# A change to a kernel

A Trainium2 kernel in Tile for eight cores. Each change is traced through the code before it is run; then its result is given, and at the end why.

## The inputs

From the reference program:

~~~python
kernel_name = 'mk_adaln_d2_jaxref_r8_0a9a56'
~~~

The reference program's inputs, by name, type and shape, before any split over the cores:

~~~text
L0_attn_x: bfloat16 [4, 512, 128]
L0_attn_Wqkv: bfloat16 [384, 128]
L0_attn_Wout: bfloat16 [128, 128]
L0_attn_bout: bfloat16 [128]
L0_ffn_rms_w: bfloat16 [128]
L0_ffn_gate_w: bfloat16 [8, 128]
L0_ffn_W1: bfloat16 [8, 128, 512]
L0_ffn_b1: bfloat16 [8, 512]
L0_ffn_W2: bfloat16 [8, 512, 128]
L0_ffn_b2: bfloat16 [8, 128]
L0_c: bfloat16 [4, 128]
L0_wmod: bfloat16 [128, 768]
L1_attn_past_states: bfloat16 [2, 1, 256, 128]
L1_attn_Wq: bfloat16 [128, 128]
L1_attn_bq: bfloat16 [128]
L1_attn_Wk: bfloat16 [128, 128]
L1_attn_bk: bfloat16 [128]
L1_attn_Wv: bfloat16 [128, 128]
L1_attn_bv: bfloat16 [128]
L1_attn_Wo: bfloat16 [128, 128]
L1_attn_bo: bfloat16 [128]
L1_attn_Wrq: bfloat16 [128, 128]
L1_attn_brq: bfloat16 [128]
L1_attn_Wrk: bfloat16 [128, 128]
L1_attn_brk: bfloat16 [128]
L1_attn_Wrv: bfloat16 [128, 128]
L1_attn_brv: bfloat16 [128]
L1_attn_Wg: bfloat16 [256, 128]
L1_attn_bg: bfloat16 [128]
L1_ffn_Wg: bfloat16 [128, 8]
L1_ffn_W1: bfloat16 [8, 128, 512]
L1_ffn_W3: bfloat16 [8, 128, 512]
L1_ffn_W2: bfloat16 [8, 512, 128]
L1_c: bfloat16 [4, 128]
L1_wmod: bfloat16 [128, 768]
~~~

## The kernel

This version passes the check below. Parts that the changes do not touch are left out, as marked.

~~~python
import contextlib
import numpy as np
import concourse.bass as bass
import concourse.tile as tile
from concourse import mybir
from concourse.libnrt import (
    PhysicalAddress,
    get_dma_mask_from_physical,
    logical_to_physical_core_id,
)
F32 = mybir.dt.float32
BF = mybir.dt.bfloat16
FH = mybir.dt.float16
ALU = mybir.AluOpType
ACTF = mybir.ActivationFunctionType
AX = mybir.AxisListType
SCALE = 8.0 ** -0.5
NEG = -1.0e30
def input_shard_spec():
    b = ("core_a", "core_b")
    return {
        "L0_attn_x": (b, None, None),
        "L0_c": (b, None),
        "L1_c": (b, None),
    }
# ... lines 26 to 29 left out
    def add(name, a):
        nonlocal off
        a = np.asarray(a, np.float32)
        cols[name] = (off, a.shape[1])
        parts.append(a)
        off += a.shape[1]
# ... lines 36 to 53 left out
def kernel(tc, ins, outs):
    nc = tc.nc
    out = outs[0]
    V, S, G, T = nc.vector, nc.scalar, nc.gpsimd, nc.tensor
    common, cols, percore = _tables()
    groups = [list(range(8))]
    NCOM = common.shape[1]
    com_d = nc.inline_tensor(common, name="com_tab")
    per_d = nc.inline_tensor(percore, name="per_tab")
    pid = nc.partition_id()
    par = pid % 2
    st = contextlib.ExitStack()
    with st:
        wp = st.enter_context(tc.sbuf_pool(name="w", bufs=1))
        sp = st.enter_context(tc.sbuf_pool(name="s", bufs=2))
# ... lines 69 to 72 left out
        def bmx():
            return pmx.tile([128, 512], F32, name="mx")
        def bex():
            return pex.tile([128, 512], F32, name="ex")
        def misc(dt=F32):
            return pm.tile([128, 512 if dt == F32 else 1024], dt, name="misc")
        x0 = ins["L0_attn_x"]
        SY = nc.sync
        def load(name, shape, ap, eng=None, dt=BF):
            t = wp.tile(shape, dt, name=name)
            (eng or SY).dma_start(out=t[:], in_=ap)
            return t
        def col(name, v, eng=None):
            return load(name, [128, 1], v.rearrange("(d o) -> d o", o=1), eng)
        xf = load("xf", [128, 4, 128], x0[0].rearrange("(t p) d -> p t d", p=128))
        com = load("com", [128, NCOM], com_d[:, :], S, F32)
# ... lines 89 to 94 left out
        gatew = load("gatew", [8, 128], ins["L0_ffn_gate_w"][:, :])
        bout_bc = load("bout_bc", [128, 128], ins["L0_attn_bout"].rearrange("(o d) -> o d", o=1).to_broadcast([128, 128]))
        rmsw = col("rmsw", ins["L0_ffn_rms_w"])
        past = load("past", [128, 4, 128], ins["L1_attn_past_states"].rearrange("q b (t p) d -> p (q b t) d", p=128))
# ... lines 99 to 108 left out
        b1p = wp.tile([128, 512], BF, name="b1p")
        b2p = wp.tile([128, 1024], BF, name="b2p")
        biasq = wp.tile([128, 2, 512], BF, name="biasq")
        mpl_s, mpl_r, mpad = [], [], []
        for blk in range(2):
            a = wp.tile([128, 4, 4, 32], FH, name=f"mpls{blk}")
            V.memset(a[:], 0.0)
            mpl_s.append(a)
            a = wp.tile([128, 4, 4, 32], FH, name=f"mplr{blk}")
            V.memset(a[:], 0.0)
            mpl_r.append(a)
            a = wp.tile([128, 128], FH, name=f"mpad{blk}")
            V.memset(a[:], 0.0)
            mpad.append(a)
        pts = [wp.tile([128, 512], FH, name=f"pt{i}") for i in range(8)]
        pt_n = [0]
        def next_pt(kind):
            pt_n[0] += 1
            return pts[pt_n[0] % 4 + 4 * kind] if kind < 2 else pts[pt_n[0] % 8]
        va0 = wp.tile([128, 4, 16, 17], FH, name="va0")
        var = wp.tile([128, 4, 16, 17], FH, name="var")
        va1 = wp.tile([128, 4, 16, 17], FH, name="va1")
# ... lines 131 to 133 left out
        mh = wp.tile([128, 8], F32, name="mh")
        G.memset(mh[:], -0.5)
        kz0 = wp.tile([128, 16, 512], FH, name="kz0")
        kzr = wp.tile([128, 16, 512], FH, name="kzr")
        for i in range(4):
            G.memset(kz0[:, 4 * i:4 * i + 4].rearrange("p a b -> p (a b)").bitcast(F32), 0.0)
        zero = wp.tile([128, 1], F32, name="zero")
        V.memset(zero[:], 0.0)
        for i, t in enumerate(pts):
            if i < 4:
                V.memset(t[:].rearrange("p (a k) -> p a k", a=2)[:, :, 0:64], 0.0)
            else:
                V.memset(t[:, 0:64], 0.0)
        w1 = load("w1", [128, 8, 512], ins["L0_ffn_W1"].rearrange("e d f -> d e f"))
        w2 = load("w2", [128, 8, 4, 128], ins["L0_ffn_W2"].rearrange("e (f c) d -> f e c d", c=4))
        SY.dma_start(out=b1p[0:8, :], in_=ins["L0_ffn_b1"][:, :])
        f1 = load("f1", [128, 8, 512], ins["L1_ffn_W1"].rearrange("e d f -> d e f"))
        def tab(name):
            o, n = cols[name]
            return com[:, o:o + n]
        hT1 = wp.tile([128, 2, 2, 128], FH, name="hT1")
        hTp = wp.tile([128, 2, 2, 128], FH, name="hTp")
        every = wp.tile([128, 8, 256], BF, name="every")
        S.activation(every[:].rearrange("p a b -> p (a b)").bitcast(F32), com[:, 0:1].to_broadcast([128, 1024]), ACTF.Copy, scale=0.0)
        cc = st.enter_context(tc.collective(replica_groups=groups, shared_outs=[hTp[:], every[:]], sems=3))
        sem_x = cc.sems[0:2]
        sem_g = cc.sems[2]
        idf = tab("ident")
        idb = wp.tile([128, 128], BF, name="idb")
        V.tensor_copy(idb[:], idf)
        sgq, sgk, aug, iota8, hm = tab("sgq"), tab("sgk"), tab("aug"), tab("iota8"), tab("hm")
        acopy = lambda o, i: S.activation(o, i, ACTF.Copy)
        idh = wp.tile([128, 128], FH, name="idh")
        acopy(idh[:], idf)
        hmb = wp.tile([128, 4, 128], FH, name="hmb")
        acopy(hmb[:], hm.unsqueeze(2).to_broadcast([128, 4, 128]))
        mkb = wp.tile([128, 64], BF, name="mkb")
        mqb = wp.tile([128, 256], BF, name="mqb")
        e0 = wp.tile([128, 128], BF, name="e0")
        def rstd(ms_ap, n, eps, nm):
            r = sp.tile([128, n], F32, name=f"r{n}{nm}")
            v = sp.tile([128, n], F32, name=f"v{n}{nm}")
            V.tensor_scalar(v[:], ms_ap, eps, None, ALU.add)
            G.tensor_tensor(r[:], v[:], mh[:, 0:n], ALU.pow)
            return r
        def stats(aps, nm):
            n = len(aps)
            bs = sp.tile([128, n, 6], F32, name=f"bs{n}{nm}")
            mv = sp.tile([128, n, 2], F32, name=f"mv{n}{nm}")
            for i, a in enumerate(aps):
                V.bn_stats(bs[:, i], a)
                V.bn_aggr(mv[:, i], bs[:, i])
            return mv
        def lnorm(dst_list, aps, nm):
            mv = stats(aps, nm)
            r = rstd(mv[:, :, 1], len(aps), 1e-5, nm)
            if nm == "a":
                G.tensor_scalar(one[:], r[:, 0:1], 0.0, 1.0, ALU.mult, ALU.add)
            for i, a in enumerate(aps):
                V.tensor_scalar(dst_list[i], a, mv[:, i, 0:1], r[:, i:i + 1], ALU.subtract, ALU.mult)
        one = wp.tile([128, 1], F32, name="one")
        zf = wp.tile([128, 4, 128], F32, name="zf")
        lnorm([zf[:, i] for i in range(4)], [xf[:, i] for i in range(4)], "a")
        gcopy = lambda o, i: G.tensor_scalar(o, i, one[:], None, ALU.mult)
        gcopy(mqb[:], per[:, 64:320])
        gcopy(mkb[:], per[:, 0:64])
        gzero = lambda o: gcopy(o, zero[:].to_broadcast([128, o.shape[1]]))
        gzero(b2p[:].bitcast(F32))
        gzero(biasq[:].rearrange("p a b -> p (a b)").bitcast(F32))
        SY.dma_start(out=b2p[0:1, :], in_=ins["L0_ffn_b2"].rearrange("(o e) d -> o (e d)", o=1))
        for i, n in enumerate(("bq", "brq")):
            for r in range(3):
                SY.dma_start(out=biasq[0:1, i].rearrange("p (h z) -> p h z", z=32)[:, :, 8 * r:8 * r + 8],
                             in_=ins["L1_attn_" + n].rearrange("(o h e) -> o h e", o=1, e=8))
        def mods(ct, wm, nm):
            sg = sp.tile([128, 1], F32, name="sg")
            S.activation(sg[:], ct[:], ACTF.Tanh, scale=0.5)
            sc = sp.tile([128, 1], F32, name="sc")
            hc = sp.tile([128, 1], F32, name="hc")
            V.tensor_scalar(hc[:], ct[:], 0.5, None, ALU.mult)
            V.scalar_tensor_tensor(sc[:], sg[:], 1.0, hc[:], ALU.add, ALU.mult)
            s3 = wp.tile([128, 3], BF, name="s3" + nm)
            rs = sp.tile([128, 1], F32, name="rs_")
# ... lines 217 to 224 left out
            mt = wp.tile([128, 6], F32, name="mt" + nm)
# ... lines 226 to 231 left out
            mr = wp.tile([128, 6 - s0, 128], F32, name="mr" + nm)
# ... lines 233 to 236 left out
            def clampg(g, n, neg=-0.25):
                a = sp.tile([128, n], F32, name=f"cga{n}")
                b = sp.tile([128, n], F32, name=f"cgb{n}")
                V.tensor_scalar(b[:], g, neg, None, ALU.min)
                V.scalar_tensor_tensor(a[:], g, 0.25, b[:], ALU.max, ALU.subtract)
                V.scalar_tensor_tensor(a[:], g, 0.0, a[:], ALU.is_ge, ALU.mult)
                V.tensor_tensor(g, a[:], b[:], ALU.add)
# ... lines 244 to 247 left out
            def finish():
                pos = wp.tile([128, 1], F32, name="pos")
                V.tensor_scalar(pos[:], hf[:, 256:257], 0.0, 1.0, ALU.mult, ALU.add)
                neg = wp.tile([128, 1], F32, name="neg")
                V.tensor_scalar(neg[:], pos[:], -0.25, None, ALU.mult)
                V.tensor_scalar(mr[:, 2], mr[:, 2], pos[:], None, ALU.add)
                clampg(mr[:, 0], 128, neg[:])
                clampg(mr[:, 3], 128, neg[:])
            return mt, mr, finish
        mt0, mr0, mods0_end = mods(c0, wmod0, "0")
        def replicate(name, src, eng):
            t = wp.tile([128, 4, 4, 32], BF, name=name)
            G.memset(t[:, :, :, 24:32], 0.0)
            for r in range(3):
                eng(t[:, :, :, 8 * r:8 * r + 8], src.rearrange("p (g j e) -> p g j e", g=4, j=4))
            return t
        def trps(src, n=128):
            ps = misc(BF)
            T.transpose(ps[:, 0:n], src, idb[0:n, 0:n])
            return ps[:, 0:n]
        wq0 = replicate("wq0", trps(wqkv[:, 0]), acopy)
        wk0 = replicate("wk0", trps(wqkv[:, 1]), acopy)
        wv0 = wp.tile([128, 128], BF, name="wv0")
        acopy(wv0[:], trps(wqkv[:, 2]))
        woutT = wp.tile([128, 128], F32, name="woutT")
        acopy(woutT[:], trps(wout[:]))
        gwT = wp.tile([128, 8], F32, name="gwT")
        acopy(gwT[:], trps(gatew[:], 8))
        gcopy(e0[:], tab("e0"))
        e2 = wp.tile([128, 128], BF, name="e2")
# ... lines 278 to 282 left out
        wo1 = wp.tile([128, 128], F32, name="wo1")
        gcopy(wo1[:], wl["Wo"][:])
        wgt = wp.tile([128, 8], F32, name="wgt")
# ... lines 286 to 288 left out
        def ksplit(dst, ps, p):
            n = ps.shape[1]
            t = sp.tile([128, 512], FH, name="kst")
            S.activation(t[:, 0:n], ps, ACTF.Identity, bias=aug[:, p:p + 1])
            V.scalar_tensor_tensor(dst, t[:, 0:n], sgk[:, p:p + 1], ps, ALU.mult, ALU.add)
        def vsplit(va, kb, n, ps):
            v = ps.rearrange("p (k h e) -> p k h e", k=n, h=16)
            for k in range(n):
                S.activation(va[:, kb + k, :, 0:8], v[:, k], ACTF.Copy)
                V.tensor_tensor(va[:, kb + k, :, 8:16], v[:, k], va[:, kb + k, :, 0:8], ALU.subtract)
        def qsplit(ps):
            t = sp.tile([128, 512], FH, name="qst")
            S.activation(t[:], ps, ACTF.Copy)
            q = sp.tile([128, 4, 128], FH, name="qs")
            V.scalar_tensor_tensor(q[:].rearrange("p g q -> p (g q)"), t[:], sgq[:, 0:1], ps, ALU.mult, ALU.add)
            return q
        def qmask(q):
            m = sp.tile([128, 4, 4, 128], FH, name="qm")
            for g in range(2):
                V.tensor_tensor(m[:, g], q[:, g].unsqueeze(1).to_broadcast([128, 4, 128]), hmb[:], ALU.mult)
            for j in range(4):
                S.activation(m[:, 2:4, j], q[:, 2:4], ACTF.Copy, scale=hm[:, j:j + 1])
            return m[:].rearrange("p g j q -> p (g j) q")
        def attn_half(st_, ks, blk):
            qs, qm = st_["q"], st_["qm"]
            mpl = mpl_s[blk]
            cq = sp.tile([128, 4, 128], FH, name="cq")
            st_["cq"] = cq
            mh2 = sp.tile([128, 2, 4, 4], F32, name="mh2")
            for hf_ in range(2):
                for un in range(8):
                    b = bmx()
                    g, j = un // 2, 2 * un % 4
                    for i in range(2):
                        T.matmul(b[:, 256 * i:256 * i + 256], qm[:, 2 * un + i], ks[:, g, 256 * hf_:256 * hf_ + 256], start=True, stop=True)
                    V.tensor_reduce(mh2[:, hf_, g, j:j + 2], b[:].rearrange("p (a t) -> p a t", a=2), AX.X, ALU.max, negate=True)
                    if hf_ and un % 4 == 3:
                        V.tensor_tensor(mpl[:, g - 1:g + 1, :, 24], mh2[:, 0, g - 1:g + 1], mh2[:, 1, g - 1:g + 1], ALU.min)
                        max_rows(mpl, g, cq, qs)
                    yield
        def max_rows(mpl, g, cq, qs):
            mps = misc()
            for i, k in enumerate((g - 1, g)):
                T.matmul(mps[:, i * 128:(i + 1) * 128], mpl[:, k].rearrange("p j z -> p (j z)"), idh[:], start=True, stop=True)
            V.tensor_tensor(cq[:, g - 1:g + 1], mps[:, 0:256].rearrange("p (g q) -> p g q", q=128), qs[:, g - 1:g + 1], ALU.add)
        def attn_max(st_, qa, ka, P, causal, blk):
            qs = st_["q"]
            mpl = (mpl_s if P == 1 else mpl_r)[blk]
            cq = sp.tile([128, 4, 128], FH, name="cq")
            st_["cq"] = cq
            small = causal and blk == 0
            for un in range(8 if small else 16):
                b = bmx()
                if small:
                    for i in range(2):
                        h = 2 * un + i
                        T.matmul(b[:, 256 * i:256 * i + 256], idb[:], mqb[:], start=True, stop=False)
                        T.matmul(b[:, 256 * i:256 * i + 256], qa(h), ka(h)[:, 0:256], start=False, stop=True)
                    h0, n = 2 * un, 2
                else:
                    h0, n = un, 1
                    if causal:
                        T.matmul(b[:, 256:512], idb[:], mqb[:], start=True, stop=False)
                        T.matmul(b[:, 256:512], qa(h0), ka(h0)[:, 256:512], start=False, stop=True)
                        T.matmul(b[:, 0:256], qa(h0), ka(h0)[:, 0:256], start=True, stop=True)
                    else:
                        T.matmul(b[:], qa(h0), ka(h0), start=True, stop=True)
                g, j = h0 // 4, h0 % 4
                if P == 2:
                    V.tensor_reduce(mpl[:, g, j, 24:26], b[:].rearrange("p (q t) -> p q t", q=2), AX.X, ALU.max, negate=True)
                else:
                    V.tensor_reduce(mpl[:, g, j:j + n, 24], b[:].rearrange("p (a t) -> p a t", a=n), AX.X, ALU.max, negate=True)
                if (h0 + n) % 8 == 0:
                    max_rows(mpl, g, cq, qs)
                yield
        def attn_exp(key, st_, kz, va, P, causal, blk):
            cq = st_["cq"]
            t1 = sp.tile([128, 2, 2, 16, 8], F32, name="t1")[:, 0:P]
            small = causal and blk == 0
            kind = (0 if small else 1) if causal else 2
            for p in range(P):
                ot = po.tile([128, 512], F32, name="o")
                o = ot[:, 0:272].rearrange("p (h e) -> p h e", h=16)
                pend = []
                for un in range(8 if small or P == 2 else 16):
                    if small:
                        pcs = [(256 * i + 128 * s, 2 * un + i, 1 - s, 64 * (1 - s)) for i in range(2) for s in range(2)]
                    elif causal:
                        pcs = [(128 * s, un, 3 - s, 64 * (s == 0)) for s in range(4)]
                    elif P == 2:
                        pcs = [(256 * i + 128 * s, 2 * un + i, 2 * p + s, 0) for i in range(2) for s in range(2)]
                    else:
                        pcs = [(128 * s, un, s, 0) for s in range(4)]
                    b = bex()
                    for c_, h, kb, q0 in pcs:
                        diag = causal and kb >= (0 if small else 2)
                        T.matmul(b[:, c_ + q0:c_ + 128], kz[:, h, kb * 128:(kb + 1) * 128], cq[:, h // 4, q0:128], start=True, stop=not diag)
                        if diag:
                            T.matmul(b[:, c_ + q0:c_ + q0 + 64], idb[:], mkb[:], start=False, stop=True)
                    pt = next_pt(kind)
                    if small:
                        v = lambda t: t[:].rearrange("p (a k) -> p a k", a=2)[:, :, 64:256]
                    elif causal:
                        v = lambda t: t[:, 64:512]
                    else:
                        v = lambda t: t[:]
                    S.activation(v(pt), v(b), ACTF.Exp, scale=SCALE)
                    def pv(pcs=pcs, pt=pt):
                        hs_ = [x[1] for x in pcs]
                        for k, (c_, h, kb, q0) in enumerate(pcs):
                            T.matmul(o[:, h], pt[:, c_:c_ + 128], va[:, kb, h], start=(k == 0 or hs_[k - 1] != h),
                                     stop=(k == len(pcs) - 1 or hs_[k + 1] != h))
                    pend.append(pv)
                    if len(pend) > 2:
                        pend.pop(0)()
                    yield
                for f_ in pend:
                    f_()
                rc = sp.tile([128, 16], F32, name="rc")
                V.reciprocal(rc[:], o[:, :, 16])
                V.tensor_tensor(t1[:, p].rearrange("p l h e -> p h l e"), o[:, :, 0:16].rearrange("p h (l e) -> p h l e", l=2),
                                rc[:].unsqueeze(2).unsqueeze(3).to_broadcast([128, 16, 2, 8]), ALU.mult)
                yield
            ps = misc()
            n = 2 * P
            tv = t1.rearrange("p a l h e -> p (a l) (h e)")
            for k in range(n):
                T.matmul(ps[:, 0:128], tv[:, k], idf, start=(k == 0), stop=(k == n - 1))
            st_["c"] = ps[:, 0:128]
            yield
        tp = misc()
        for i in range(4):
            T.transpose(tp[:, i * 128:(i + 1) * 128], zf[:, i], idf)
        hf = wp.tile([128, 512], F32, name="hf")
        hTs = wp.tile([128, 2, 512], FH, name="hTs")
        for c_ in (slice(0, 256), slice(256, 512)):
            S.activation(hTs[:, 0, c_], tp[:, c_], ACTF.Identity, scale=mt0[:, 1:2], bias=mt0[:, 0:1])
            V.tensor_scalar(hf[:, c_], tp[:, c_], mt0[:, 1:2], mt0[:, 0:1], ALU.mult, ALU.add)
            V.tensor_tensor(hTs[:, 1, c_], hf[:, c_], hTs[:, 0, c_], ALU.subtract)
        hq = wp.tile([128, 2, 2, 128], FH, name="hq")
        for l in range(2):
            V.tensor_copy(hq[:, l], hTs[:, l].rearrange("p (b a c) -> p c b a", c=2, b=2)[:, bass.ds(par, 1)].rearrange("p c b a -> p (c b) a"))
        def spread(kz, ks, g0, ng, c0_, n):
            kv = kz[:].rearrange("p (g j) k -> p j g k", j=4)
            for j in range(4):
                r_ = slice(32 * j, 32 * j + 32)
                SY.dma_start(out=kv[r_, j, g0:g0 + ng, c0_:c0_ + n], in_=ks[r_, g0:g0 + ng, c0_:c0_ + n])
        def keys(ks, kz, w, parts, aug_half, bank):
            for g in range(4):
# ... lines 438 to 440 left out
                if aug_half:
                    for p in range(2):
                        ksplit(ks[:, g, 256 * p:256 * p + 256], b[:, 256 * p:256 * p + 256], p)
                else:
                    ksplit(ks[:, g], b[:], 0)
                if g % 2:
                    spread(kz, ks, g - 1, 2, 0, 512)
                yield
        def values(va, kb, w, parts):
            ps = misc()
            for i, pl in enumerate(parts):
                for k, a in enumerate(pl):
                    T.matmul(ps[:, i * 128:(i + 1) * 128], a, w, start=(k == 0), stop=(k == len(pl) - 1))
            vsplit(va, kb, len(parts), ps[:, 0:128 * len(parts)])
        ks0 = wp.tile([128, 4, 512], FH, name="ks0")
        kz1 = kz0
        xb = wp.tile([128, 2, 128], F32, name="xb")
        gab = wp.tile([128, 128], F32, name="gab")
        rmsf = wp.tile([128, 1], F32, name="rmsf")
        def l0_consts():
            mods0_end()
            V.tensor_tensor(woutT[:], woutT[:], mr0[:, 0], ALU.mult)
            V.tensor_tensor(gab[:], mr0[:, 0], bout_bc[:], ALU.mult)
            for blk in range(2):
                V.tensor_tensor(xb[:, blk], xo[:, blk], gab[:], ALU.add)
            V.tensor_copy(rmsf[:], rmsw[:])
        ksr = wp.tile([128, 4, 512], FH, name="ksr")
        prep = {}
        def prep_gen():
            prep["m1"] = mods(c1, wmod1, "1")
            yield
            tp = misc(BF)
            for i in range(4):
                T.transpose(tp[:, i * 128:(i + 1) * 128], past[:, i], idb[:])
            pT = wp.tile([128, 512], BF, name="pT")
# ... lines 476 to 479 left out
            bf = wp.tile([128, 4], F32, name="bf")
            for i, n in enumerate(("bv", "bo", "brv", "bg")):
                V.tensor_copy(bf[:, i:i + 1], bl[n][:])
            bop = wp.tile([128, 1], F32, name="bop")
# ... lines 484 to 486 left out
            bgh = wp.tile([128, 1], F32, name="bgh")
# ... lines 488 to 490 left out
        x1 = wp.tile([128, 2, 128], F32, name="x1")
        x2 = wp.tile([128, 2, 128], F32, name="x2")
        x3 = wp.tile([128, 2, 128], F32, name="x3")
        def bc_mask(m8, pool):
            r = []
            for i in range(2):
                bv = pool()[:].rearrange("p (e q) -> p e q", e=4)
                for e in range(4):
                    T.matmul(bv[:, e], m8[:, 4 * i + e:4 * i + e + 1].to_broadcast([128, 128]), idh[:], start=True, stop=True)
                r.append(bv)
            return r
        def top8(lps):
            lg = lps
            v8 = sp.tile([128, 8], F32, name="v8")
            i8 = sp.tile([128, 8], mybir.dt.uint32, name="i8")
            V.max(v8[:], lg)
            V.max_index(i8[:], v8[:], lg)
            i8f = sp.tile([128, 8], F32, name="i8f")
            V.tensor_copy(i8f[:], i8[:])
            return lg, v8, i8f
        def exchange(blk):
            for arm in tc.SwitchCoreId([mybir.EngineType.Pool], n=512):
                lg = arm.logical
                peer = lg - lg % 8 + ((lg % 8) ^ 1)
                pd = logical_to_physical_core_id(peer, arm.node_id_4, trn_type="TRN2")
                ps_ = logical_to_physical_core_id(lg, arm.node_id_4, trn_type="TRN2")
                pa = PhysicalAddress.from_phys(pd)
                mask = get_dma_mask_from_physical(ps_, pd)
                cc.remote_dma(hTp[:, blk], hT1[:, blk], remote_sem=sem_x[blk], pid=pa.pnc, routing_id=pa.rid, dma_engine_mask=mask)
        def l0_query(st_, blk):
            ps = misc()
            for g in range(4):
                for l in range(2):
                    T.matmul(ps[:, g * 128:(g + 1) * 128], wq0[:, g].rearrange("p j z -> p (j z)"), hq[:, l, blk], start=(l == 0), stop=(l == 1))
            st_["q"] = qsplit(ps[:])
            st_["qm"] = qmask(st_["q"])
        def l0_tail(st_, blk):
            ct = sp.tile([128, 128], F32, name="ct")
# ... lines 529 to 534 left out
            z = sp.tile([128, 128], F32, name="z")
# ... lines 536 to 540 left out
            ms = sp.tile([128, 1], F32, name="ms")
            zq = sp.tile([128, 128], F32, name="zq")
# ... lines 543 to 545 left out
            zh = sp.tile([128, 128], F32, name="zh")
# ... lines 547 to 550 left out
            xn = sp.tile([128, 128], F32, name="xn")
            S.activation(xn[:], tp[:, 0:128], ACTF.Copy, scale=rmsf[:])
            xs = sp.tile([128, 2, 128], FH, name="xs")
# ... lines 554 to 561 left out
            nm = sp.tile([128, 1], F32, name="nm")
            V.tensor_scalar(nm[:], v8[:, 0:1], -1.0, None, ALU.mult)
            ex = sp.tile([128, 8], F32, name="ex")
            se = sp.tile([128, 1], F32, name="se")
            S.activation(ex[:], lg, ACTF.Exp, bias=nm[:], accum_out=se[:])
            rs = sp.tile([128, 1], F32, name="rs")
# ... lines 568 to 570 left out
            mw = sp.tile([128, 8], F32, name="mw")
# ... lines 572 to 576 left out
            mbs = sp.tile([128, 8, 128], FH, name="mbs")
            xm = sp.tile([128, 2, 8, 128], FH, name="xm")
# ... lines 579 to 584 left out
            mT = sp.tile([128, 128], FH, name="mT")
            acopy(mT[:], ps[:, 0:128])
            hp = misc()
            hs = sp.tile([128, 2, 4, 128], FH, name="hs")
            hsv = hs[:].rearrange("p l c q -> p l (c q)")
            th = sp.tile([128, 512], F32, name="th")
            hsf = sp.tile([128, 512], F32, name="hsf")
            def w1_part(fc):
                for e in range(8):
                    for l in range(2):
                        T.matmul(hp[:, fc * 128:(fc + 1) * 128], w1[:, e].rearrange("p (f c) -> p c f", c=4)[:, fc], xm[:, l, e], start=(e == 0 and l == 0), stop=False)
                    if e == 3:
                        yield
                T.matmul(hp[:, fc * 128:(fc + 1) * 128], b1p[:].rearrange("p (f c) -> p c f", c=4)[:, fc], mT[:], start=False, stop=True)
                yield
            def silu_half(k):
                c_ = slice(256 * k, 256 * k + 256)
                S.activation(th[:, c_], hp[:, c_], ACTF.Tanh, scale=0.5)
                V.scalar_tensor_tensor(hsf[:, c_], th[:, c_], 1.0, hp[:, c_], ALU.add, ALU.mult)
                acopy(hsv[:, 0, c_], hsf[:, c_])
                V.tensor_tensor(hsv[:, 1, c_], hsf[:, c_], hsv[:, 0, c_], ALU.subtract)
# ... lines 606 to 613 left out
            for k in range(2):
                for g in range(2):
                    if k == 0:
                        T.matmul(b[g][:], e2[:], b2p[:, 512 * g:512 * g + 512], start=True, stop=False)
                    for l in range(2):
                        for fc in (2 * k, 2 * k + 1):
                            T.matmul(b[g][:].rearrange("p (e d) -> p e d", e=4), hs[:, l, fc], w2[:, 4 * g:4 * g + 4, fc], start=False, stop=(k == 1 and l == 1 and fc == 3))
                        yield
            bv = lambda e: b[e // 4][:, (e % 4) * 128:(e % 4 + 1) * 128]
            acc = [sp.tile([128, 128], F32, name=f"acc{i}") for i in range(2)]
            for e in range(4):
                if e < 2:
                    V.tensor_scalar(acc[e][:], bv(e), mw[:, e:e + 1], None, ALU.mult)
                else:
                    V.scalar_tensor_tensor(acc[e % 2][:], bv(e), mw[:, e:e + 1], acc[e % 2][:], ALU.mult, ALU.add)
            yield
            ys = sp.tile([128, 2, 128], F32, name="ys")
            for e in range(2):
                S.activation(ys[:, e], bv(6 + e), ACTF.Copy, scale=mw[:, 6 + e:7 + e])
            for e in range(4, 6):
                V.scalar_tensor_tensor(acc[e % 2][:], bv(e), mw[:, e:e + 1], acc[e % 2][:], ALU.mult, ALU.add)
# ... lines 635 to 637 left out
            t = sp.tile([128, 128], F32, name="t0")
# ... lines 639 to 641 left out
            z1 = sp.tile([128, 128], F32, name="z")
# ... lines 643 to 647 left out
            h1 = sp.tile([128, 128], F32, name="h1")
            mt1 = prep["m1"][0]
            S.activation(hT1[:, blk, 0], tp[:, 0:128], ACTF.Identity, scale=mt1[:, 1:2], bias=mt1[:, 0:1])
            V.tensor_scalar(h1[:], tp[:, 0:128], mt1[:, 1:2], mt1[:, 0:1], ALU.mult, ALU.add)
            V.tensor_tensor(hT1[:, blk, 1], h1[:], hT1[:, blk, 0], ALU.subtract)
            exchange(blk)
            yield
        def adv(g, n=1000):
            for _ in range(n):
                try:
                    next(g)
                except StopIteration:
                    return
        def merge(*jobs):
            tot = max(n for _, n in jobs)
            done = [0] * len(jobs)
            for t in range(1, tot + 1):
                for i, (g, n) in enumerate(jobs):
                    while done[i] * tot < n * t:
                        adv(g, 1)
                        done[i] += 1
        A = [{}, {}]
        f3, f2 = w1, w2
        ks1 = ks0
        def key_part(part, src):
            c_ = slice(128 * part, 128 * part + 128)
            b = bmx()
            for g in range(4):
                for l in range(2):
                    T.matmul(b[:, g * 128:(g + 1) * 128], wk1[:, g].rearrange("p j z -> p (j z)"), src[:, l], start=(l == 0), stop=(l == 1))
            t = sp.tile([128, 512], FH, name="kst")
            S.activation(t[:], b[:], ACTF.Identity, bias=aug[:, 0:1])
            V.scalar_tensor_tensor(ks1[:, :, c_], t[:].rearrange("p (g k) -> p g k", g=4), sgk[:, 0:1], b[:].rearrange("p (g k) -> p g k", g=4), ALU.mult, ALU.add)
            yield
        def val_part(part, src):
            values(va1, part, wl["Wv"][:], [[src[:, l] for l in range(2)]])
        yo = wp.tile([128, 2, 128], BF, name="yo")
        def qproj(w, parts, bi):
            ps = misc()
            for g in range(4):
                for k, a in enumerate(parts):
                    T.matmul(ps[:, g * 128:(g + 1) * 128], w[:, g].rearrange("p j z -> p (j z)"), a, start=(k == 0), stop=False)
                T.matmul(ps[:, g * 128:(g + 1) * 128], biasq[:, bi, g * 128:(g + 1) * 128], e0[:], start=False, stop=True)
            return qsplit(ps[:])
        def l1_mid(st_, blk):
            bop = prep["bop"]
            ct = sp.tile([128, 128], F32, name="ct")
            acopy(ct[:], st_["c"])
            yield
            ps = misc()
            T.matmul(ps[:, 0:128], wo1[:], ct[:], start=True, stop=True)
            yield
            oT = sp.tile([128, 128], F32, name="oT")
            V.tensor_scalar(oT[:], ps[:, 0:128], bop[:], None, ALU.add)
            os_ = sp.tile([128, 2, 128], FH, name="os")
            V.tensor_copy(os_[:, 0], oT[:])
            V.tensor_tensor(os_[:, 1], oT[:], os_[:, 0], ALU.subtract)
            st_["q"] = qproj(wrq1, [os_[:, 0], os_[:, 1]], 1)
            st_["oT"], st_["os"] = oT, os_
            yield
        def l1_mix(st_, blk):
            oT, os_ = st_["oT"], st_["os"]
            mt1, bgh, brv = prep["m1"][0], prep["bgh"], prep["brv"]
            rT = sp.tile([128, 128], F32, name="rT")
            V.tensor_scalar(rT[:], st_["c"], 0.5, brv, ALU.mult, ALU.add)
            rTh = sp.tile([128, 128], FH, name="rTh")
            V.tensor_copy(rTh[:], rT[:])
            yield
            ps = misc()
            for l in range(2):
                T.matmul(ps[:, 0:128], wg2[:, 0], os_[:, l], start=(l == 0), stop=False)
            T.matmul(ps[:, 0:128], wg2[:, 1], rTh[:], start=False, stop=True)
            tg = sp.tile([128, 128], F32, name="tg")
            S.activation(tg[:], ps[:, 0:128], ACTF.Tanh, scale=0.5, bias=bgh[:])
            yield
            df = sp.tile([128, 128], F32, name="df")
# ... lines 724 to 726 left out
            mx = sp.tile([128, 128], F32, name="mx")
# ... lines 728 to 731 left out
            yield
            V.tensor_tensor(x3[:, blk], x2[:, blk], tp[:, 0:128], ALU.add)
            z = sp.tile([128, 128], F32, name="z")
            lnorm([z[:]], [x3[:, blk]], "e")
            yield
            tp = misc()
            T.transpose(tp[:, 0:128], z[:], idf)
            yield
            xf3 = sp.tile([128, 128], F32, name="xn")
            V.tensor_scalar(xf3[:], tp[:, 0:128], mt1[:, 4:5], mt1[:, 3:4], ALU.mult, ALU.add)
            xn = sp.tile([128, 128], FH, name="xn3")
            acopy(xn[:], xf3[:])
            yield
            ps = misc()
            T.matmul(ps[:, 0:8], xf3[:], wgt[:], start=True, stop=True)
            lg, v8, i8f = top8(ps[:, 0:8])
            yield
            dd = sp.tile([128, 1], F32, name="dd")
            V.tensor_tensor(dd[:], v8[:, 0:1], v8[:, 1:2], ALU.subtract)
            th = sp.tile([128, 1], F32, name="th1")
            S.activation(th[:], dd[:], ACTF.Tanh, scale=0.5)
            wa = sp.tile([128, 1], F32, name="wa")
            V.tensor_scalar(wa[:], th[:], 0.5, 0.5, ALU.mult, ALU.add)
            wb = sp.tile([128, 1], F32, name="wb")
            V.tensor_scalar(wb[:], th[:], -0.5, 0.5, ALU.mult, ALU.add)
            ma = sp.tile([128, 8], F32, name="ma")
            V.tensor_scalar(ma[:], iota8, i8f[:, 0:1], wa[:], ALU.is_equal, ALU.mult)
            mb_ = sp.tile([128, 8], F32, name="mb_")
            V.tensor_scalar(mb_[:], iota8, i8f[:, 1:2], wb[:], ALU.is_equal, ALU.mult)
            m8 = sp.tile([128, 8], FH, name="m8")
            V.tensor_tensor(m8[:], ma[:], mb_[:], ALU.add)
            yield
            mb = bc_mask(m8[:], bmx)
            xm = sp.tile([128, 2, 8, 128], FH, name="xm")[:, 0]
            for i in range(2):
                V.tensor_tensor(xm[:, 4 * i:4 * i + 4], mb[i], xn[:].unsqueeze(1).to_broadcast([128, 4, 128]), ALU.mult)
            st_["xn"], st_["xm"] = xn, xm
            yield
        def l1_ffn(st_, blk):
            xn, xm = st_["xn"], st_["xm"]
            yt = po.tile([128, 512], F32, name="o")
            y = yt[:, 0:128]
            for e in range(8):
                b1, b3 = bex(), bmx()
                for fc in range(4):
                    T.matmul(b1[:, fc * 128:(fc + 1) * 128], f1[:, e].rearrange("p (f c) -> p c f", c=4)[:, fc], xn[:], start=True, stop=True)
                yield
                for fc in range(4):
                    T.matmul(b3[:, fc * 128:(fc + 1) * 128], f3[:, e].rearrange("p (f c) -> p c f", c=4)[:, fc], xm[:, e], start=True, stop=True)
                sl = sp.tile([128, 512], F32, name="th")
                S.activation(sl[:], b1[:], ACTF.Silu)
                g = sp.tile([128, 4, 128], FH, name="g")
                V.tensor_tensor(g[:].rearrange("p c q -> p (c q)"), b3[:], sl[:], ALU.mult)
                yield
                for fc in range(4):
                    T.matmul(y, g[:, fc], f2[:, e, fc], start=(e == 0 and fc == 0), stop=(e == 7 and fc == 3))
                yield
            t = sp.tile([128, 128], F32, name="t0")
            V.tensor_tensor(t[:], y, prep["m1"][1][:, 0], ALU.mult)
            V.tensor_tensor(yo[:, blk], t[:], x3[:, blk], ALU.add)
            yield
        B = [{}, {}]
        def l1_query(blk):
            B[blk]["q"] = qproj(wq1, [hT1[:, blk, l] for l in range(2)], 0)
            B[blk]["qm"] = qmask(B[blk]["q"])
        def l1_keys(blk):
            yield from key_part(2 * blk, hT1[:, blk])
            if not blk:
                l1_query(blk)
                yield
            cc.wait_inc(sem_x[blk], 16, acquire=[hTp[:, blk]])
            yield from key_part(2 * blk + 1, hTp[:, blk])
            spread(kz1, ks1, 0, 4, 256 * blk, 256)
        def l1_late():
            yield
            l1_query(1)
            for blk in range(2):
                yield
                val_part(2 * blk, hT1[:, blk])
                yield
                val_part(2 * blk + 1, hTp[:, blk])
        def l1_back(blk):
            yield from attn_exp("", B[blk], kz1, va1, 1, False, blk)
            yield from l1_mid(B[blk], blk)
        def l1_rec(blk):
            yield from attn_exp("", B[blk], kzr, var, 2, False, blk)
            yield from l1_mix(B[blk], blk)
        def l0_vals():
            values(va0, 0, wv0[:], [[hTs[:, l, kb * 128:(kb + 1) * 128] for l in range(2)] for kb in range(4)])
            yield
        def l0_back(blk):
            yield from attn_exp("", A[blk], kz0, va0, 1, True, blk)
            yield from l0_tail(A[blk], blk)
        k0 = keys(ks0, kz0, wk0, [hTs[:, 0], hTs[:, 1]], False, bex)
        m0, m1 = [attn_max(A[i], lambda h, i=i: A[i]["qm"][:, h], lambda h: ks0[:, h // 4], 1, True, i) for i in range(2)]
        l0_query(A[0], 0)
        adv(k0, 1)
        adv(m0, 1)
        adv(k0, 1)
        adv(m0, 2)
        adv(k0, 1)
        adv(m0, 2)
        adv(k0, 1)
        l0_query(A[1], 1)
        adv(m0, 2)
        adv(l0_vals())
        l0_consts()
        adv(m0)
        b0, b1 = l0_back(0), l0_back(1)
        merge((m1, 8), (b0, 8))
        pg = prep_gen()
        merge((m1, 8), (b0, 6), (b1, 6))
        merge((b1, 12), (b0, 8), (pg, 2))
        merge((b1, 12), (b0, 16), (pg, 6))
        adv(pg)
        merge((b1, 10), (b0, 6))
        adv(b0)
        q0 = l1_keys(0)
        merge((b1, 5), (q0, 3))
        adv(q0)
        m0 = attn_half(B[0], ks1, 0)
        merge((b1, 8), (m0, 8))
        adv(b1)
        SY.dma_start(out=f3[:], in_=ins["L1_ffn_W3"].rearrange("e d f -> d e f"))
        SY.dma_start(out=f2[:], in_=ins["L1_ffn_W2"].rearrange("e (f c) d -> f e c d", c=4))
        adv(l1_keys(1))
        m1 = attn_max(B[1], lambda h: B[1]["qm"][:, h], lambda h: ks1[:, h // 4], 1, False, 1)
        recm = lambda i: attn_max(B[i], lambda h: B[i]["q"][:, h // 4], lambda h: kzr[:, h], 2, False, i)
        e0_, e1_ = l1_back(0), l1_back(1)
        merge((m0, 8), (l1_late(), 6))
        merge((m1, 8), (e0_, 9))
        merge((m1, 4), (e0_, 6))
        adv(e0_)
        merge((m1, 4), (e1_, 5))
        adv(m1)
        m0 = recm(0)
        merge((m0, 8), (e1_, 12))
        r0, r1 = l1_rec(0), l1_rec(1)
        merge((m0, 4), (e1_, 6))
        adv(e1_)
        merge((m0, 4), (r0, 4))
        adv(m0)
        m1 = recm(1)
        merge((m1, 8), (r0, 9))
        merge((m1, 8), (r0, 8), (r1, 4))
        adv(m1)
        merge((r1, 15), (r0, 10))
        adv(r0)
        f0, f1_ = l1_ffn(B[0], 0), l1_ffn(B[1], 1)
        merge((f0, 22), (r1, 11))
        adv(r1), adv(f0)
        adv(f1_)
        outv = out.rearrange("b (k a c) d -> b a c k d", c=2, k=2)
        nc.sync.dma_start(out=outv[0][:, 0], in_=yo[:])
        for arm in tc.SwitchCoreId([mybir.EngineType.Pool], n=512):
            lg = arm.logical
            rk = lg % 8
            if rk != 0:
                pd = logical_to_physical_core_id(lg - rk, arm.node_id_4, trn_type="TRN2")
                ps_ = logical_to_physical_core_id(lg, arm.node_id_4, trn_type="TRN2")
                pa = PhysicalAddress.from_phys(pd)
                mask = get_dma_mask_from_physical(ps_, pd)
                cc.remote_dma(every[:, rk], yo[:].rearrange("p k d -> p (k d)"), remote_sem=sem_g, pid=pa.pnc, routing_id=pa.rid, dma_engine_mask=mask)
            else:
                cc.wait_inc(sem_g, 16 * 3 + 8 * 4, acquire=[every[:]])
        ev = every[:].rearrange("p (b c) (k d) -> p b c k d", c=2, k=2)
        nc.sync.dma_start(out=outv[0][:, 1], in_=ev[:, 0, 1])
        for i in range(2, 8):
            b, k = i // 2, i % 2
            (nc.sync if k else S).dma_start(out=out.rearrange("b (k a c) d -> b k a c d", c=2, k=2)[b, k], in_=ev[:, b, :, k])
~~~

## The check

Each version is built for the chip and then run in the instruction-level simulator with its race detector on. The run must end, and the outputs must be finite and agree with the reference within bounds. A version can fail by a data race, a semaphore race, a deadlock, NaN or inf, wrong values, a read of memory that it has not written, or a refusal by the build. The simulator fills memory that was never written with NaN and refuses most reads of bytes that still belong to an earlier tile. Tile gives a tile its slot at its first write; tiles of one tag take their slots in the order in which the code first writes them, while other ready work may be reordered; a deadlock over slots is found when the kernel is built.

## Change 1, to the kernel above

~~~diff
--- before.py
+++ after.py
@@ -153,11 +153,11 @@
             return com[:, o:o + n]
         hT1 = wp.tile([128, 2, 2, 128], FH, name="hT1")
         hTp = wp.tile([128, 2, 2, 128], FH, name="hTp")
-        every = wp.tile([128, 8, 256], BF, name="every")
-        S.activation(every[:].rearrange("p a b -> p (a b)").bitcast(F32), com[:, 0:1].to_broadcast([128, 1024]), ACTF.Copy, scale=0.0)
-        cc = st.enter_context(tc.collective(replica_groups=groups, shared_outs=[hTp[:], every[:]], sems=3))
+        every = wp.tile([128, 2, 8, 128], BF, name="every")
+        S.activation(every[:].rearrange("p k r d -> p (k r d)").bitcast(F32), com[:, 0:1].to_broadcast([128, 1024]), ACTF.Copy, scale=0.0)
+        cc = st.enter_context(tc.collective(replica_groups=groups, shared_outs=[hTp[:], every[:]], sems=4))
         sem_x = cc.sems[0:2]
-        sem_g = cc.sems[2]
+        sem_g = cc.sems[2:4]
         idf = tab("ident")
         idb = wp.tile([128, 128], BF, name="idb")
         V.tensor_copy(idb[:], idf)
@@ -369,6 +369,7 @@
             for p in range(P):
                 ot = po.tile([128, 512], F32, name="o")
                 o = ot[:, 0:272].rearrange("p (h e) -> p h e", h=16)
+                oc = lambda h, kb: h if P == 1 else 8 * (kb // 2) + h % 8
                 pend = []
                 for un in range(8 if small or P == 2 else 16):
                     if small:
@@ -376,7 +377,7 @@
                     elif causal:
                         pcs = [(128 * s, un, 3 - s, 64 * (s == 0)) for s in range(4)]
                     elif P == 2:
-                        pcs = [(256 * i + 128 * s, 2 * un + i, 2 * p + s, 0) for i in range(2) for s in range(2)]
+                        pcs = [(256 * i + 128 * s, 8 * p + 2 * (un // 2) + i, 2 * (un % 2) + s, 0) for i in range(2) for s in range(2)]
                     else:
                         pcs = [(128 * s, un, s, 0) for s in range(4)]
                     b = bex()
@@ -396,7 +397,7 @@
                     def pv(pcs=pcs, pt=pt):
                         hs_ = [x[1] for x in pcs]
                         for k, (c_, h, kb, q0) in enumerate(pcs):
-                            T.matmul(o[:, h], pt[:, c_:c_ + 128], va[:, kb, h], start=(k == 0 or hs_[k - 1] != h),
+                            T.matmul(o[:, oc(h, kb)], pt[:, c_:c_ + 128], va[:, kb, h], start=(k == 0 or hs_[k - 1] != h),
                                      stop=(k == len(pcs) - 1 or hs_[k + 1] != h))
                     pend.append(pv)
                     if len(pend) > 2:
@@ -406,8 +407,14 @@
                     f_()
                 rc = sp.tile([128, 16], F32, name="rc")
                 V.reciprocal(rc[:], o[:, :, 16])
-                V.tensor_tensor(t1[:, p].rearrange("p l h e -> p h l e"), o[:, :, 0:16].rearrange("p h (l e) -> p h l e", l=2),
-                                rc[:].unsqueeze(2).unsqueeze(3).to_broadcast([128, 16, 2, 8]), ALU.mult)
+                if P == 1:
+                    V.tensor_tensor(t1[:, p].rearrange("p l h e -> p h l e"), o[:, :, 0:16].rearrange("p h (l e) -> p h l e", l=2),
+                                    rc[:].unsqueeze(2).unsqueeze(3).to_broadcast([128, 16, 2, 8]), ALU.mult)
+                else:
+                    for i in range(2):
+                        V.tensor_tensor(t1[:, i, :, 8 * p:8 * p + 8].rearrange("p l h e -> p h l e"),
+                                        o[:, 8 * i:8 * i + 8, 0:16].rearrange("p h (l e) -> p h l e", l=2),
+                                        rc[:, 8 * i:8 * i + 8].unsqueeze(2).unsqueeze(3).to_broadcast([128, 8, 2, 8]), ALU.mult)
                 yield
             ps = misc()
             n = 2 * P
@@ -681,7 +688,6 @@
             yield
         def val_part(part, src):
             values(va1, part, wl["Wv"][:], [[src[:, l] for l in range(2)]])
-        yo = wp.tile([128, 2, 128], BF, name="yo")
         def qproj(w, parts, bi):
             ps = misc()
             for g in range(4):
@@ -741,6 +747,7 @@
             V.tensor_scalar(xf3[:], tp[:, 0:128], mt1[:, 4:5], mt1[:, 3:4], ALU.mult, ALU.add)
             xn = sp.tile([128, 128], FH, name="xn3")
             acopy(xn[:], xf3[:])
+            st_["xn"] = xn
             yield
             ps = misc()
             T.matmul(ps[:, 0:8], xf3[:], wgt[:], start=True, stop=True)
@@ -765,31 +772,58 @@
             xm = sp.tile([128, 2, 8, 128], FH, name="xm")[:, 0]
             for i in range(2):
                 V.tensor_tensor(xm[:, 4 * i:4 * i + 4], mb[i], xn[:].unsqueeze(1).to_broadcast([128, 4, 128]), ALU.mult)
-            st_["xn"], st_["xm"] = xn, xm
-            yield
-        def l1_ffn(st_, blk):
-            xn, xm = st_["xn"], st_["xm"]
+            st_["xm"] = xm
+            yield
+        def l1_ffn_a(st_, blk):
+            xn = st_["xn"]
+            st_["sl"] = []
+            for e in range(8):
+                b1 = bex()
+                for fc in range(4):
+                    T.matmul(b1[:, fc * 128:(fc + 1) * 128], f1[:, e].rearrange("p (f c) -> p c f", c=4)[:, fc], xn[:], start=True, stop=True)
+                sl = kz1[:, 8 * blk + e]
+                S.activation(sl, b1[:], ACTF.Silu)
+                st_["sl"].append(sl)
+                yield
+        def l1_ffn_b(st_, blk):
+            xm = st_["xm"]
             yt = po.tile([128, 512], F32, name="o")
             y = yt[:, 0:128]
+            pend = []
             for e in range(8):
-                b1, b3 = bex(), bmx()
-                for fc in range(4):
-                    T.matmul(b1[:, fc * 128:(fc + 1) * 128], f1[:, e].rearrange("p (f c) -> p c f", c=4)[:, fc], xn[:], start=True, stop=True)
-                yield
+                b3 = bmx()
                 for fc in range(4):
                     T.matmul(b3[:, fc * 128:(fc + 1) * 128], f3[:, e].rearrange("p (f c) -> p c f", c=4)[:, fc], xm[:, e], start=True, stop=True)
-                sl = sp.tile([128, 512], F32, name="th")
-                S.activation(sl[:], b1[:], ACTF.Silu)
-                g = sp.tile([128, 4, 128], FH, name="g")
-                V.tensor_tensor(g[:].rearrange("p c q -> p (c q)"), b3[:], sl[:], ALU.mult)
+                g = ks1[:, e % 4].rearrange("p (c q) -> p c q", c=4)
+                V.tensor_tensor(ks1[:, e % 4], b3[:], st_["sl"][e], ALU.mult)
+                def last(e=e, g=g):
+                    for fc in range(4):
+                        T.matmul(y, g[:, fc], f2[:, e, fc], start=(e == 0 and fc == 0), stop=(e == 7 and fc == 3))
+                pend.append(last)
+                if e > 1:
+                    pend.pop(0)()
                 yield
-                for fc in range(4):
-                    T.matmul(y, g[:, fc], f2[:, e, fc], start=(e == 0 and fc == 0), stop=(e == 7 and fc == 3))
-                yield
+            for f_ in pend:
+                f_()
             t = sp.tile([128, 128], F32, name="t0")
             V.tensor_tensor(t[:], y, prep["m1"][1][:, 0], ALU.mult)
-            V.tensor_tensor(yo[:, blk], t[:], x3[:, blk], ALU.add)
-            yield
+            V.tensor_tensor(every[:, blk, 0], t[:], x3[:, blk], ALU.add)
+            yield
+        def gather(blk):
+            for arm in tc.SwitchCoreId([mybir.EngineType.Pool], n=512):
+                lg = arm.logical
+                rk = lg % 8
+                if rk != 0:
+                    pd = logical_to_physical_core_id(lg - rk, arm.node_id_4, trn_type="TRN2")
+                    ps_ = logical_to_physical_core_id(lg, arm.node_id_4, trn_type="TRN2")
+                    pa = PhysicalAddress.from_phys(pd)
+                    mask = get_dma_mask_from_physical(ps_, pd)
+                    cc.remote_dma(every[:, blk, rk], every[:, blk, 0], remote_sem=sem_g[blk], pid=pa.pnc, routing_id=pa.rid, dma_engine_mask=mask)
+        def finish(blk):
+            for arm in tc.SwitchCoreId([mybir.EngineType.Pool], n=512):
+                if arm.logical % 8 == 0:
+                    cc.wait_inc(sem_g[blk], 16 * 3 + 8 * 4, acquire=[every[:, blk]])
+            SY.dma_start(out=out.rearrange("b (k a c) d -> k a b (c d)", c=2, k=2)[blk], in_=every[:, blk].rearrange("p (b c) d -> p b (c d)", c=2))
         B = [{}, {}]
         def l1_query(blk):
             B[blk]["q"] = qproj(wq1, [hT1[:, blk, l] for l in range(2)], 0)
@@ -858,44 +892,33 @@
         m1 = attn_max(B[1], lambda h: B[1]["qm"][:, h], lambda h: ks1[:, h // 4], 1, False, 1)
         recm = lambda i: attn_max(B[i], lambda h: B[i]["q"][:, h // 4], lambda h: kzr[:, h], 2, False, i)
         e0_, e1_ = l1_back(0), l1_back(1)
-        merge((m0, 8), (l1_late(), 6))
-        merge((m1, 8), (e0_, 9))
-        merge((m1, 4), (e0_, 6))
+        lt = l1_late()
+        merge((m0, 4), (lt, 4))
+        merge((m0, 4), (e0_, 3), (lt, 2))
+        adv(m0)
+        merge((m1, 12), (e0_, 15))
+        merge((m1, 4), (e0_, 3), (e1_, 2))
         adv(e0_)
-        merge((m1, 4), (e1_, 5))
-        adv(m1)
         m0 = recm(0)
-        merge((m0, 8), (e1_, 12))
+        merge((m0, 14), (e1_, 16))
         r0, r1 = l1_rec(0), l1_rec(1)
-        merge((m0, 4), (e1_, 6))
+        merge((m0, 2), (e1_, 3), (r0, 1))
         adv(e1_)
-        merge((m0, 4), (r0, 4))
-        adv(m0)
         m1 = recm(1)
-        merge((m1, 8), (r0, 9))
-        merge((m1, 8), (r0, 8), (r1, 4))
-        adv(m1)
-        merge((r1, 15), (r0, 10))
+        merge((m1, 14), (r0, 16))
+        merge((m1, 2), (r0, 1), (r1, 3))
+        merge((r1, 16), (r0, 12))
         adv(r0)
-        f0, f1_ = l1_ffn(B[0], 0), l1_ffn(B[1], 1)
-        merge((f0, 22), (r1, 11))
-        adv(r1), adv(f0)
-        adv(f1_)
-        outv = out.rearrange("b (k a c) d -> b a c k d", c=2, k=2)
-        nc.sync.dma_start(out=outv[0][:, 0], in_=yo[:])
-        for arm in tc.SwitchCoreId([mybir.EngineType.Pool], n=512):
-            lg = arm.logical
-            rk = lg % 8
-            if rk != 0:
-                pd = logical_to_physical_core_id(lg - rk, arm.node_id_4, trn_type="TRN2")
-                ps_ = logical_to_physical_core_id(lg, arm.node_id_4, trn_type="TRN2")
-                pa = PhysicalAddress.from_phys(pd)
-                mask = get_dma_mask_from_physical(ps_, pd)
-                cc.remote_dma(every[:, rk], yo[:].rearrange("p k d -> p (k d)"), remote_sem=sem_g, pid=pa.pnc, routing_id=pa.rid, dma_engine_mask=mask)
-            else:
-                cc.wait_inc(sem_g, 16 * 3 + 8 * 4, acquire=[every[:]])
-        ev = every[:].rearrange("p (b c) (k d) -> p b c k d", c=2, k=2)
-        nc.sync.dma_start(out=outv[0][:, 1], in_=ev[:, 0, 1])
-        for i in range(2, 8):
-            b, k = i // 2, i % 2
-            (nc.sync if k else S).dma_start(out=out.rearrange("b (k a c) d -> b k a c d", c=2, k=2)[b, k], in_=ev[:, b, :, k])
+        fa, fb = l1_ffn_a(B[0], 0), l1_ffn_b(B[0], 0)
+        merge((r1, 2), (fa, 4))
+        merge((r1, 5), (fa, 4), (fb, 6))
+        adv(fb)
+        gather(0)
+        fa, fb = l1_ffn_a(B[1], 1), l1_ffn_b(B[1], 1)
+        adv(r1, 1)
+        merge((r1, 3), (fa, 7))
+        adv(r1), adv(fa)
+        finish(0)
+        adv(fb)
+        gather(1)
+        finish(1)
~~~

### Trace

1. The hunks in order.
 - `every` becomes `[128, 2, 8, 128]`, zeroed as before; `sems=4`; `sem_g` becomes two semaphores.
 - `attn_exp` gains `oc`; for `P == 2` the pieces, the `o` columns and the `t1` writes are reindexed by head half.
 - `yo` is removed; `every[:, blk, 0]` takes its place.
 - `l1_mix` sets `st_["xn"]` earlier.
 - `l1_ffn` splits into `l1_ffn_a` (writes `kz1[:, 8 * blk + e]`) and `l1_ffn_b` (writes `ks1[:, e % 4]`, one `o` bank).
 - `gather` and `finish` carry the remote sends, waits and output DMAs per block.
 - The schedule changes: `lt`, `e0_`, `r0`, `r1`, `fa`, `fb` are interleaved differently.

2. `every`: 2·8·128 bf16 = 4096 bytes per partition, the same as 8·256. Viewed as F32 it is 1024 columns, matching `to_broadcast([128, 1024])`. No size growth, and `yo` frees 512 bytes.

3. The `P == 2` indexing. For p=0, un=0 the pieces are heads 0 and 1 with kb 0, 1; un=1 gives the same heads with kb 2, 3; un=7 gives heads 6 and 7 with kb 2, 3. For p=1, un=7 gives heads 14 and 15. Each p covers 8 heads by 4 key blocks. `oc` gives `8 * (kb // 2) + h % 8`, so columns 0 to 7 hold past half 0 and columns 8 to 15 hold half 1, all 16 written. Can a `start=True` spoil another column's sum? Each group is two adjacent matmuls, kb even then odd, closed before the next start. The Trainium skill's PSUM page says the first matmul clears the bank's bits but not its data, so finished columns stay. `t1[:, i, :, 8 * p:8 * p + 8]` takes `o[:, 8 * i:8 * i + 8]`, shapes [128, 8, 2, 8] on every operand, one PSUM input. Correct.

4. When may `r0` begin? `recm(0)` runs `max_rows` at units 7 and 15, filling groups 0-1, then 2-3. The p=0 pass reads only `cq[:, 0:2]`. `r0`'s one early step comes after 14 units of `m0`, so groups 0-1 are in place; the rest of `r0` runs after `m0` has had its 16 units. The same holds for `r1` after `m1`.

5. When may `e0_` begin? `attn_half` has 16 steps: eight in `merge((b1, 8), (m0, 8))`, four in `merge((m0, 4), (lt, 4))`, four in the next merge. Its `max_rows` calls fall at steps 12 and 16. The three early steps of `e0_` use heads 0, 1, 2, all group 0, written at step 12. The `cq` side closes there.

6. Is `va1` complete when `e0_` first uses it? Steps of `l1_late`: the first `next` stops at the bare `yield`; the second runs `l1_query(1)`; the third `val_part(0, ...)`; the fourth `val_part(1, ...)`; the fifth `val_part(2, ...)`; the sixth `val_part(3, ...)`. After `merge((m0, 4), (lt, 4))` four are done, so blocks 0 and 1 of `va1` exist.
 Now `merge((m0, 4), (e0_, 3), (lt, 2))`, with tot 4 and the condition `done[i] * tot < n * t`:
 t=1: m0; e0_ (0<3) to 1; lt (0<2) to 1, that is `val_part(2)`.
 t=2: m0; e0_ (4<6) to 2; lt (4<4) not.
 t=3: m0; e0_ (8<9) to 3; then lt (4<6) to 2, that is `val_part(3)`.
 t=4: m0 only.
 So at t=3 the third step of `e0_` is issued before `val_part(3)`.

7. What does that third step issue? un=0 leaves one entry in `pend`, un=1 leaves two, un=2 makes three, and `if len(pend) > 2: pend.pop(0)()` runs `pv` for head 0. Its pieces are `[(128 * s, un, s, 0) for s in range(4)]`, so the fourth matmul reads `va[:, 3, 0]`, which is `va1[:, 3, 0, 0:17]`. The values at `va1[:, 3, :, 0:16]` come from `vsplit(va, kb, ...)` with kb=3, called only from `val_part(3)`. Nothing printed before it writes those 16 columns.
 Can Tile repair the order? Tile tracks dependencies from the order in which the instructions are traced: the read comes first, so the later `vsplit` is ordered after the matmul, not before. The other version ran all six steps of `l1_late()` before `e0_` started, so this is new.

8. What is in those bytes? `va1` is a `bufs=1` tile of its own. Lines 131 to 133 after its creation are left out; column 16 must hold the constant for the row sum, and it is presumably set there. Whether they initialise columns 0 to 15 as well is not printed. If they touch only column 16, the matmul reads never-written memory, NaN in the simulator. If the whole tile is filled with a constant, head 0 of block 0 sums a constant in place of a quarter of its values, and the result is finite but wrong. Head 0's `o[:, 0]` is never recomputed, so in the second case the fault enters `t1` and then the output. Heads 1 onward run after t=3 and are correct.

9. The remaining places. `l1_ffn_a` overwrites `kz1` after `adv(e1_)`, its last reader, and `ks1` is last read by `m1` of the non-recurrent pass. `ks1[:, e % 4]` is rewritten at e+4, whose earlier reader `last` was issued at e+2; Tile orders the pair. In `merge((r1, 5), (fa, 4), (fb, 6))` `fa` already has four entries and gets to at least as many as `fb` consumes: fb step t reads `sl[t - 1]` with 4 + ceil(4t/6) made.

10. Slots: the third `qs` of block 0, from `l1_mid(0)`, needs `l1_query(0)`'s released, and `adv(m0)` precedes it. `recm(0)`'s `cq` needs the B[0] one released, and `adv(e0_)` precedes; `recm(1)` follows `adv(e1_)`. The bank counts of the PSUM pools are left out.

11. `gather`/`finish`: each `sem_g[blk]` receives only its own block's sends, with seven senders and the same masks as 16·3 + 8·4. Receiving slots 1 to 7 are disjoint from the local slot 0. Core 0's Pool wait for block 0 sits after its own last `r1` work, and the other cores' sends for block 0 depend on nothing later from core 0. The output view `k a b (c d)` is [128, 4, 256] on both sides, with rank = 2b + c as before.

12. Weighing. The new softmax indexing, semaphores and gather hold. The early start of `e0_` does not: `pv` for head 0 reads `va1` block 3 ahead of `val_part(3)`, certain in the traced order. The likely form is a read of memory not yet written; wrong finite values are the alternative if the left-out lines fill the whole tile. The forecast is a failure on an unwritten read.

Verdict before the run: it reads memory that it has not written, or goes out of bounds (chance of passing: 5 in 100).

### Result

The version read memory that it had not written, or went out of bounds.

~~~text
concourse.bass_interp.WorkerFailure: Worker process crashed during simulation: 5 (exit code 1), 6 (exit code 1)
Worker 5 raised RuntimeError: Attempt to read data for sbuf tensor va1_198 (id: 52) accessed memory that's partially uninitialized
(The other workers' errors are in this exception's `raised`, and on stderr.)
~~~

## Trying a fix

Steps 6 and 7 found this fault. Worker 5's `va1_198` is `va1`; "partially uninitialized" fits block 3 of head 0, with column 16 likely set beforehand. Worker 6 is listed only as crashed. The list order in `merge((m0, 4), (e0_, 3), (lt, 2))` must put `val_part(3)` first.

~~~diff
--- before.py
+++ after.py
@@ -895,5 +895,5 @@
         lt = l1_late()
         merge((m0, 4), (lt, 4))
-        merge((m0, 4), (e0_, 3), (lt, 2))
+        merge((m0, 4), (lt, 2), (e0_, 3))
         adv(m0)
         merge((m1, 12), (e0_, 15))
~~~

At t=3 `lt` now takes its second step, `val_part(3)`, before `e0_` takes its third, so head 0 reads four written blocks. The step counts and space totals stay the same; `m0` still leads, so groups 0 and 1 of `cq` are ready. The later merges keep their producers ahead. The remaining risk is a second fault in the unrun gather, the FFN split or the hidden PSUM pool counts. Chance of passing: 87 in 100.

The patched version passed the check.

The patched version passed; it was not run on a chip. The run confirms that tracing `val_part(3)` before the third step of `e0_` cures the fault. Both job counts stay, so no interleaving is given up. "`m0` still leads, so groups 0 and 1 of `cq` are ready" gives a false reason: step 12 of `m0` had filled them before this merge. That column 16 was "likely set beforehand" is a guess at left-out lines.

## Why change 1 failed

The deciding rule comes from the code's traced order and from Tile's tracking of it: a read traced first is never made to wait for a later write. Before the change these lines were protected by `merge((m0, 8), (l1_late(), 6))`, which ran all of the value blocks before `e0_` took a step. A chip would be harmed too (not run): head 0 of block 0 would weight whatever bytes lay there.

The trace in hindsight. Steps 6 and 7 decided it, and their counts hold.

Step 4 is off by one. It says "comes after 14 units of `m0`", but `m0` goes first at t=1 of `merge((m0, 2), (e1_, 3), (r0, 1))`, so 15 units precede the step. Its conclusion stands.

Step 11 is wrong in "Core 0's Pool wait for block 0 sits after its own last `r1` work". `cc.wait_inc` by default executes nothing and holds no engine; core 0's later accesses to `every[:, blk]` wait for the count.

Step 8 rested on left-out lines and left two outcomes open. The message settles that the tile was not wholly filled. The trace named no second fault, and the patched version showed none.

To carry over. When a change interleaves a consumer generator with its producer, count the advances of both, including job order within one `merge` step, and check that each deferred read such as `pend.pop(0)()` is traced after every write it needs.
